# A change to a kernel

A Trainium2 kernel in Tile for eight cores. Each change is traced through the code before it is run; then its result is given, and at the end why.

## The inputs

From the reference program:

~~~python
kernel_name = 'mk_flamingo_gated_d1_seqx_r4_95759a'
_drawn_inputs = setup_float32
def setup_float32(seed: int=0):
    np.random.seed(seed)
    _w = jnp.asarray
    def _rec_inputs():
        import jax
        import jax.numpy as jnp
        _rk = jax.random.key(0)
        x = 7.22e-05 + 1 * jax.random.normal(jax.random.fold_in(_rk, 1), (16, 128, 512), jnp.float32)
        _lenS = 128 - jax.random.randint(jax.random.fold_in(_rk, 7), (16,), 0, max(1, 128 // 4) + 1, jnp.int32)
        _lenS2 = 128 - jax.random.randint(jax.random.fold_in(_rk, 8), (16,), 0, max(1, 128 // 4) + 1, jnp.int32)
        _ctx_2048P = jax.random.normal(jax.random.fold_in(_rk, 11), (16, 16, 512), jnp.float32)
        _ctx_2048c = jax.random.dirichlet(jax.random.fold_in(_rk, 511), 0.3 * jnp.ones((16,), jnp.float32), (16, 128))
        _ctx_2048t = jnp.einsum('bsk,bkd->bsd', _ctx_2048c, _ctx_2048P)
        _ctx_2048t = _ctx_2048t * jax.lax.rsqrt(jnp.mean(jnp.square(_ctx_2048t)) + 1e-12) * 0.953939
        ctx_2048 = 4.13588e-05 + 0.999923 * (_ctx_2048t + 0.3 * jax.random.normal(jax.random.fold_in(_rk, 611), (16, 128, 512), jnp.float32))
        _g = jax.random.normal(jax.random.fold_in(_rk, 9001), (2, 1), jnp.float32)
        _g = jnp.sign(_g) * jnp.maximum(jnp.abs(_g), 1.0) + (_g == 0) * 1.0
        g_xattn = _g[0]
        g_ffn = _g[1]
        return (x, ctx_2048, g_xattn, g_ffn)
    x, ctx_2048, g_xattn, g_ffn = _rec_inputs()
    def _L0_xattn_setup():
        import jax, jax.numpy as jnp
        import numpy as np
        N_HEAD = 8
        key = jax.random.key(0)
        k1, k2, k3 = jax.random.split(key, 3)
        b, d, m = (4, 256, 512)
        c, n = (256, 512)
        q = jax.random.normal(k1, (b, d, m), dtype=jnp.float32)
        k = jax.random.normal(k2, (d // d * b, d, n), dtype=jnp.float32).reshape(b, d, n)
        v = jax.random.normal(k3, (b, c, n), dtype=jnp.float32)
        return {'q': q, 'k': k, 'v': v}
    _L0_xattn_all = _L0_xattn_setup()
    _L0_xattn_in = {k: v for k, v in _L0_xattn_all.items() if k in ()}
    del _L0_xattn_all
    def _L0_ffn_setup():
        import jax, jax.numpy as jnp
        import numpy as np
        B, S, H, E = (4, 512, 512, 8)
        key = jax.random.key(0)
        k_x, k_wg, k_w, k_b = jax.random.split(key, 4)
        x = jax.random.normal(k_x, (B, S, H), dtype=jnp.float32)
        wg = jax.random.normal(k_wg, (H, E), dtype=jnp.float32) * (1.0 / np.sqrt(H))
        W = jax.random.normal(k_w, (E, H, H), dtype=jnp.float32) * (1.0 / np.sqrt(H))
        b = jax.random.normal(k_b, (E, H), dtype=jnp.float32) * 0.01
        return {'x': x, 'wg': wg, 'W': W, 'b': b}
    _L0_ffn_all = _L0_ffn_setup()
    _L0_ffn_in = {k: v for k, v in _L0_ffn_all.items() if k in ('wg', 'W', 'b')}
    del _L0_ffn_all
    return {'x': x, 'ctx_2048': ctx_2048, 'g_xattn': g_xattn, 'g_ffn': g_ffn, 'L0_ffn_wg': _L0_ffn_in['wg'], 'L0_ffn_W': _L0_ffn_in['W'], 'L0_ffn_b': _L0_ffn_in['b']}
def setup_float32(seed=0):
    import zlib
    import numpy as np
    out = dict(_drawn_inputs(seed))
    spreads = {}
    factors = {'L0_ffn_b': 8.0}
    for name, (base, spread) in spreads.items():
        noise = np.random.default_rng([zlib.crc32(name.encode()), seed]).standard_normal(out[name].shape)
        drawn = base * np.exp(spread * noise) if base else spread * noise
        out[name] = jnp.asarray(drawn.astype(out[name].dtype))
    for name, factor in factors.items():
        out[name] = (out[name] * factor).astype(out[name].dtype)
    return out
def setup_inputs():
    return {k: jnp.asarray(v).astype(jnp.bfloat16) for k, v in setup_float32(0).items()}
~~~

## The kernel

This version passes the check below.

~~~python
import concourse.bass as bass
from concourse import mybir
from concourse.masks import make_identity
ALU = mybir.AluOpType
ACTF = mybir.ActivationFunctionType
AX = mybir.AxisListType
BF = mybir.dt.bfloat16
F32 = mybir.dt.float32
U32 = mybir.dt.uint32
GROUPS = [list(range(8))]
SHARD = ("core_a", "core_b", "hbm")
def input_shard_spec():
    return {
        "x": (SHARD, None, None),
        "ctx_2048": (SHARD, None, None),
        "L0_ffn_W": (SHARD, None, None),
    }
def kernel(tc, ins, outs):
    nc = tc.nc
    x, ctx = ins["x"], ins["ctx_2048"]
    W, wg, bias = ins["L0_ffn_W"], ins["L0_ffn_wg"], ins["L0_ffn_b"]
    gx, gf = ins["g_xattn"], ins["g_ffn"]
    out = outs[0]
    V, G, S, T = nc.vector, nc.gpsimd, nc.scalar, nc.tensor
    with (
        tc.sbuf_pool(name="const", bufs=1) as cp,
        tc.sbuf_pool(name="work", bufs=2) as wp,
        tc.sbuf_pool(name="probs", bufs=3) as pp,
        tc.psum_pool(name="ps_s", bufs=2) as pss,
        tc.psum_pool(name="ps_a", bufs=1) as psa,
        tc.psum_pool(name="ps_x", bufs=1) as psx,
    ):
        x0 = [cp.tile([128, 512], BF, name=f"x0{b}") for b in range(2)]
        kk = [cp.tile([128, 512], BF, name=f"kk{b}") for b in range(2)]
        wsb = cp.tile([128, 4, 512], BF, name="wsb")
        wgs = cp.tile([128, 4, 8], BF, name="wgs")
        bsb = cp.tile([40, 512], BF, name="bsb")
        th_in = cp.tile([128, 2], BF, name="th_in")
        th = cp.tile([128, 2], F32, name="th")
        nc.sync.dma_start(out=x0[0][:], in_=x[0])
        S.dma_start(out=kk[0][:], in_=ctx[0])
        nc.sync.dma_start(out=wsb[:], in_=W[0].rearrange("(c p) h -> p c h", p=128))
        S.dma_start(out=x0[1][:], in_=x[1])
        S.dma_start(out=kk[1][:], in_=ctx[1])
        nc.sync.dma_start(out=wgs[:], in_=wg.rearrange("(c p) e -> p c e", p=128))
        nc.sync.dma_start(out=bsb[32:40, :], in_=bias[:, :])
        nc.sync.dma_start(out=th_in[:, 0:1], in_=gx[None, :].to_broadcast([128, 1]))
        xT = [cp.tile([128, 4, 128], BF, name=f"xT{b}") for b in range(2)]
        vT = [cp.tile([128, 4, 8, 17], BF, name=f"vT{b}") for b in range(2)]
        qh = [[cp.tile([128, 512], BF, name=f"qh{b}{h}") for h in range(8)] for b in range(2)]
        dummy = cp.tile([128, 1], F32, name="dummy")
        wm = cp.tile([128, 512], BF, name="wm")
        hidx = cp.tile([128, 8], mybir.dt.int32, name="hidx")
        hshr = cp.tile([128, 8], mybir.dt.int32, name="hshr")
        hmask = cp.tile([128, 8], F32, name="hmask")
        nhalf = cp.tile([128, 1], F32, name="nhalf")
        ident = cp.tile([128, 128], BF, name="ident")
        avg = cp.tile([128, 128], BF, name="avg")
        iota8 = cp.tile([128, 8], F32, name="iota8")
        def consts():
            V.memset(dummy[:], 0.0)
            S.activation(dummy[:], dummy[:], ACTF.Exp)
            V.memset(wm[:], 0.0)
            G.iota(hidx[:], pattern=[[-16, 8]], base=0, channel_multiplier=1)
            G.memset(nhalf[:], -0.5)
            make_identity(nc, ident[:])
            for b in range(2):
                V.memset(vT[b][:, :, :, 16:17], 1.0)
            V.memset(avg[:], 1.0 / 512)
            V.tensor_scalar(hshr[:], hidx[:], 4, None, ALU.arith_shift_right)
            V.tensor_scalar(hmask[:], hshr[:], 0, None, ALU.is_equal)
        def consts2():
            G.iota(
                iota8[:], pattern=[[1, 8]], base=0, channel_multiplier=0, allow_small_or_imprecise_dtypes=True
            )
            G.dma_start(out=th_in[:, 1:2], in_=gf[None, :].to_broadcast([128, 1]))
        def rstd_of(dst, var_ap, n):
            ve = wp.tile([128, 1], F32, name="ve")
            V.tensor_scalar(ve[:n], var_ap, 1e-5, None, ALU.add)
            G.tensor_tensor(dst, ve[:n], nhalf[:n], ALU.pow)
        stat = {}
        def prep(b):
            st = wp.tile([128, 6], F32, name="bnst")
            V.bn_stats(st[:], x0[b][:])
            ag = cp.tile([128, 2], F32, name=f"bnag{b}")
            V.bn_aggr(ag[:], st[:])
            rs = wp.tile([128, 1], F32, name="rs")
            rstd_of(rs[:], ag[:, 1:2], 128)
            rm = cp.tile([128, 8], F32, name=f"rm{b}")
            V.tensor_scalar(rm[:], hmask[:], rs[:], None, ALU.mult)
            stat[b] = (ag, rm)
        def prep_q(b, h):
            ag, rm = stat[b]
            V.tensor_scalar(qh[b][h][:], x0[b][:], ag[:, 0:1], rm[:, h : h + 1], ALU.subtract, ALU.mult)
        def tr_v(b):
            tv = psx.tile([128, 4, 128], BF, name="xx")
            for c in range(4):
                T.transpose(tv[:, c], kk[b][:, c * 128 : (c + 1) * 128], ident[:])
            V.tensor_copy(vT[b][:, :, :, 0:16], tv[:].rearrange("p c (h r) -> p c h r", h=8))
        def tr_x(b):
            tx = psx.tile([128, 4, 128], BF, name="xx")
            for c in range(4):
                T.transpose(tx[:, c], x0[b][:, c * 128 : (c + 1) * 128], ident[:])
            V.tensor_copy(xT[b][:], tx[:])
        wT = cp.tile([128, 4, 512], BF, name="wT")
        wall = cp.tile([128, 8, 2048], BF, name="wall")
        def w_tr(c):
            tw = psx.tile([128, 512], BF, name="xx")
            for o in range(4):
                T.transpose(tw[:, o * 128 : (o + 1) * 128], wsb[:, o, c * 128 : (c + 1) * 128], ident[:])
            V.tensor_copy(wT[:, c], tw[:])
        def w_gather():
            with tc.collective(replica_groups=GROUPS, shared_outs=[wall[:]], sems=1) as cc:
                inc = cc.remote_dma_broadcast_einops(
                    wall[:], wT[:].rearrange("p c o -> p (c o)"), remote_sem=cc.sems[0], repeat="R p f -> S p R f"
                )
                cc.wait_inc(cc.sems[0], inc, acquire=[wall[:]])
        items = [(g, j, c) for g in range(4) for j in range(4) for c in range(4)]
        units, i = [], 0
        while i < 64:
            units.append(items[i : i + 3])
            i += 3
        acc = {}
        def qk_exp(u):
            its = units[u]
            n = 3
            sp = pss.tile([128, n, 512], F32, name="s")
            for k, (g, j, c) in enumerate(its):
                b, h = g // 2, g % 2 * 4 + j
                T.matmul(
                    sp[:, k], lhsT=kk[b][:, c * 128 : (c + 1) * 128], rhs=qh[b][h][:], start=True, stop=True,
                )
            pr = pp.tile([128, n, 512], BF, name="p")
            S.activation(pr[:, : len(its)], sp[:, : len(its)], ACTF.Exp, scale=0.25)
            return pr
        def pv(pr, k, g, j, c):
            b, h = g // 2, g % 2 * 4 + j
            if c == 0 and j == 0:
                acc[g] = psa.tile([128, 4, 4, 17], F32, name="acc")
            for mc in range(4):
                T.matmul(
                    acc[g][:, mc, j], lhsT=pr[:, k, mc * 128 : (mc + 1) * 128], rhs=vT[b][:, c, h],
                    start=(c == 0 and j == 0 and mc == 0), stop=(c == 3 and j == 3 and mc == 3),
                    skip_group_check=True,
                )
        def act_tiles(nm, dt):
            return [cp.tile([128, 4, 128], dt, name=f"{nm}{b}") for b in range(2)]
        x1T, x1b = act_tiles("x1T", F32), act_tiles("x1b", BF)
        xh, xl, sq = act_tiles("xh", BF), act_tiles("xl", BF), act_tiles("sq", BF)
        def part(t, p):
            return t[:, :, 64 * p : 64 * p + 64].rearrange("p a (j r) -> p a j r", j=4)
        def post_attn(g):
            b, p = g // 2, g % 2
            a = acc[g]
            rec = wp.tile([128, 4, 4], F32, name="rec")
            V.reciprocal(rec[:], a[:, :, :, 16])
            at = wp.tile([128, 4, 4, 16], F32, name="at")
            V.scalar_tensor_tensor(
                at[:].rearrange("p a j r -> p (a j) r"), a[:, :, :, 0:16].rearrange("p a j r -> p (a j) r"),
                th[:, 0:1], rec[:].rearrange("p a j -> p (a j)").unsqueeze(2).to_broadcast([128, 16, 16]),
                ALU.mult, ALU.mult,
            )
            V.tensor_tensor(part(x1T[b], p), at[:], part(xT[b], p), ALU.add)
            V.tensor_copy(part(x1b[b], p), part(x1T[b], p))
        def center(g):
            b, p = g // 2, g % 2
            m = psx.tile([128, 4, 16], F32, name="xx")
            for mc in range(4):
                T.matmul(m[:], lhsT=avg[:], rhs=part(x1b[b], p)[:, mc], start=mc == 0, stop=mc == 3)
            xc = wp.tile([128, 4, 4, 16], F32, name="xc")
            V.tensor_tensor(xc[:], part(x1T[b], p), m[:].unsqueeze(1).to_broadcast([128, 4, 4, 16]), ALU.subtract)
            V.tensor_copy(part(xh[b], p), xc[:])
            V.tensor_tensor(part(xl[b], p), xc[:], part(xh[b], p), ALU.subtract)
            V.tensor_tensor(part(sq[b], p), part(xh[b], p), part(xh[b], p), ALU.mult)
        def ffn(b):
            n = 128
            tail = b == 1
            center(2 * b + 1)
            yield 120, 1900 + 300 * tail, False
            lg = psx.tile([n, 9], F32, name="xx")
            for mc in range(4):
                T.matmul(lg[:, 8:9], lhsT=sq[b][:, mc], rhs=avg[:, 0:1], start=mc == 0, stop=False, skip_group_check=True)
                T.matmul(lg[:, 0:8], lhsT=xh[b][:, mc], rhs=wgs[:, mc], start=False, stop=False, skip_group_check=True)
            for mc in range(4):
                T.matmul(lg[:, 0:8], lhsT=xl[b][:, mc], rhs=wgs[:, mc], start=False, stop=mc == 3, skip_group_check=True)
            rs = wp.tile([n, 1], F32, name="rs2")
            rstd_of(rs[:], lg[:, 8:9], n)
            ls = wp.tile([n, 8], F32, name="ls")
            V.tensor_copy(ls[:], lg[:, 0:8])
            mx = wp.tile([n, 8], F32, name="mx")
            V.max(mx[:], ls[:])
            nm = wp.tile([n, 1], F32, name="nm")
            V.tensor_scalar(nm[:], mx[:, 0:1], rs[:], -1.0, ALU.mult, ALU.mult)
            mi = wp.tile([n, 8], U32, name="mi")
            V.max_index(mi[:], mx[:], ls[:])
            mif = wp.tile([n, 1], F32, name="mif")
            V.tensor_copy(mif[:], mi[:, 0:1])
            oh = wp.tile([n, 8], F32, name="oh")
            V.tensor_scalar(oh[:], iota8[:n], mif[:], th[:n, 1:2], ALU.is_equal, ALU.mult)
            yield 220, 1300, ACTS
            ex = wp.tile([n, 8], F32, name="ex")
            sm = wp.tile([n, 1], F32, name="sm")
            S.activation(ex[:], ls[:], ACTF.Exp, bias=nm[:], scale=rs[:], accum_out=sm[:])
            rc = wp.tile([n, 1], F32, name="rc")
            V.reciprocal(rc[:], sm[:])
            cc = wp.tile([n, 40], BF, name="cc")
            V.memset(cc[:, 8:32], 0.0)
            V.tensor_scalar(cc[:, 0:8], oh[:], rc[:], rs[:], ALU.mult, ALU.mult)
            V.tensor_scalar(cc[:, 32:40], oh[:], rc[:], None, ALU.mult)
            yield 0, 1500, False
            xm = wp.tile([128, 8, 4, n], BF, name="xm")
            def masks(h):
                mp = psx.tile([128, 4, n], F32, name="xx")
                for e in range(4):
                    T.matmul(
                        mp[:, e], lhsT=cc[:, h * 4 + e : h * 4 + e + 1].to_broadcast([n, 128]), rhs=ident[:],
                        start=True, stop=True,
                    )
                ms = wp.tile([128, 4, n], BF, name="ms")
                if tail:
                    S.copy(ms[:], mp[:])
                else:
                    V.tensor_copy(ms[:], mp[:])
                for e in range(4):
                    V.tensor_tensor(
                        xm[:, h * 4 + e], xh[b][:], ms[:, e].unsqueeze(1).to_broadcast([128, 4, n]), ALU.mult
                    )
            masks(0)
            yield 300, 1100 + 900 * (1 - tail), False
            masks(1)
            yield 300, (300 if tail else 1e6), True
            ov = out.rearrange("(r b) t f -> b t r f", b=2)[b]
            free = pss.tile([128, 3, 512], F32, name="s")
            os = [free[:, 0, 0:256], free[:, 1, 0:256]]
            for k, o in enumerate(os):
                lo, f = 256 * k, 256
                for mc in range(2):
                    T.matmul(
                        o[:, mc * 128 : mc * 128 + 128], lhsT=x1b[b][:, 2 * k + mc], rhs=ident[:],
                        start=mc == 0, stop=False, skip_group_check=True,
                    )
                yield 130, 0, True
                for e in range(8):
                    if k == 0 and e == 5:
                        ct = psx.tile([40, n], BF, name="xx")
                        T.transpose(ct[:], cc[:], ident[:n, :n])
                        cs = wp.tile([40, n], BF, name="cs")
                        V.tensor_copy(cs[:], ct[:])
                    for mc in range(4):
                        T.matmul(
                            o[:, 0:f], lhsT=xm[:, e, mc], rhs=wall[:, e, mc * 512 + lo : mc * 512 + lo + f],
                            start=False, stop=False, skip_group_check=True,
                        )
                        if mc % 2:
                            yield 300, 0, True
                T.matmul(
                    o[:, 0:f], lhsT=cs[32:40], rhs=bsb[32:40, lo : lo + f], start=False, stop=True,
                    skip_group_check=True,
                )
                y = cp.tile([128, f], BF, name=f"y{b}{k}")
                if tail:
                    S.copy(y[:, 0:128], o[:, 0:128])
                    V.tensor_copy(y[:, 128:f], o[:, 128:f])
                else:
                    V.tensor_copy(y[:], o[:, 0:f])
                ev = cp.tile([128, 8, f], BF, name=f"ev{b}{k}")
                with tc.collective(replica_groups=GROUPS, shared_outs=[ev[:]], sems=1) as cc2:
                    inc = cc2.remote_dma_broadcast_einops(
                        ev[:], y[:], remote_sem=cc2.sems[0], repeat="R p f -> S p R f"
                    )
                    cc2.wait_inc(cc2.sems[0], inc, acquire=[ev[:]])
                nc.sync.dma_start(out=ov[:, :, lo : lo + f], in_=ev[:])
                yield 250, 0, True
            yield 0, 0, True
        ACTS = "acts"
        class Task:
            def __init__(self, gen, ready, bulk=False):
                self.gen, self.ready, self.bulk = gen, ready, bulk
        def once(fn, cost):
            fn()
            yield cost, 0, False
        back = []
        def step_back(t, bulk_ok, act_ok=True):
            for task in sorted(back, key=lambda q: q.bulk is True):
                if task.ready > t or (task.bulk is True and not bulk_ok) or (task.bulk is ACTS and not act_ok):
                    continue
                try:
                    cost, delay, task.bulk = next(task.gen)
                except StopIteration:
                    back.remove(task)
                    return 0.0
                task.ready = t + cost + delay
                return cost
            return None
        PE, ACT, DVE, POOL = (
            mybir.EngineType.PE, mybir.EngineType.Activation, mybir.EngineType.DVE, mybir.EngineType.Pool,
        )
        nu = len(units)
        prs, pend, exp_end = {}, [], {}
        state = {"pe": 0.0, "hold": 0.0}
        def add(fn, cost, ready):
            back.append(Task(once(fn, cost), ready, True))
        def qk_step(u):
            prs[u] = qk_exp(u)
            state["pe"] += 266 * len(units[u])
            exp_end[u] = max(exp_end.get(u - 1, 0.0), state["pe"] + 200) + len(units[u]) * 427 + 50
        def pv_step():
            while pend:
                pr, k, it = pend[0]
                if it[1] == 0 and it[2] == 0 and state["pe"] < state["hold"]:
                    break
                pend.pop(0)
                pv(pr, k, *it)
                state["pe"] += 100
                if it[1] == 3 and it[2] == 3:
                    g = it[0]
                    post_attn(g)
                    state["hold"] = state["pe"] + 800
                    if g % 2 == 0:
                        back.append(Task(once(lambda: center(g), 150), state["pe"] + (1800 if g == 0 else 6000)))
                    else:
                        back.append(Task(ffn(g // 2), state["pe"] + (1700 if g == 1 else 2400)))
        def settle():
            while back:
                for task in back:
                    task.ready = 0.0
                state["pe"] += step_back(state["pe"], True)
        def fill(until, least):
            n = 0
            while True:
                c = step_back(state["pe"], state["pe"] + 100 < until or n < least)
                if c is None:
                    if state["pe"] + 100 >= until:
                        break
                    state["pe"] += 50
                else:
                    n += c > 0
                    state["pe"] += c
        done_q = set()
        def need_q(u):
            for g, j, c in units[u] if u < nu else []:
                if (g // 2, g % 2 * 4 + j) not in done_q:
                    done_q.add((g // 2, g % 2 * 4 + j))
                    prep_q(g // 2, g % 2 * 4 + j)
        def heat(n):
            warm = psx.tile([128, 512], F32, name="xx")
            for _ in range(n):
                T.matmul(warm[:], lhsT=wm[:, 0:128], rhs=wm[:], start=True, stop=True)
        def unit_step(u):
            if u > 0:
                bulk = False
                fill(exp_end.get(u - 1, exp_end[min(u - 1, nu - 1)]), 1 if bulk else 0)
                state["pe"] = max(state["pe"], exp_end[u - 1] + 150 if u <= nu else 0)
            need_q(u + 3)
            if u + 1 < nu:
                qk_step(u + 1)
            state["pe"] += step_back(state["pe"], False, False) or 0.0
            if u == 4:
                S.activation(th[:], th_in[:], ACTF.Tanh)
            if 1 <= u <= nu:
                pend.extend((prs[u - 1], k, it) for k, it in enumerate(units[u - 1]))
            pv_step()
        def w_chain():
            for c in range(4):
                w_tr(c)
                yield 430, 700, True
            w_gather()
            yield 0, 0, True
        with tc.manual_schedule(engines={PE, ACT, DVE, POOL}):
            consts()
            heat(6)
            prep(0)
            need_q(0)
            tr_v(0)
            heat(4)
            qk_step(0)
            need_q(1)
            need_q(2)
            unit_step(0)
            consts2()
            back.append(Task(w_chain(), 0, True))
            add(lambda: tr_x(0), 300, 4500)
            for u in range(1, 6):
                unit_step(u)
                if u == 2:
                    prep(1)
            settle()
        with tc.manual_schedule(engines={PE, ACT}):
            add(lambda: tr_v(1), 300, 8000)
            add(lambda: tr_x(1), 300, 10000)
            for u in range(6, nu + 1):
                unit_step(u)
            while pend:
                state["pe"] = max(state["pe"], state["hold"])
                pv_step()
            for task in back:
                task.ready = min(task.ready, state["pe"] + 3000)
                if task.bulk is True:
                    task.ready = 0.0
            while back:
                c = step_back(state["pe"], True)
                state["pe"] += 50 if c is None else c
~~~

## The check

Each version is built for the chip and then run in the instruction-level simulator with its race detector on. The run must end, and the outputs must be finite and agree with the reference within bounds. A version can fail by a data race, a semaphore race, a deadlock, NaN or inf, wrong values, a read of memory that it has not written, or a refusal by the build. The simulator fills memory that was never written with NaN and refuses most reads of bytes that still belong to an earlier tile. Tile gives a tile its slot at its first write; tiles of one tag take their slots in the order in which the code first writes them, while other ready work may be reordered; a deadlock over slots is found when the kernel is built. The race detector takes semaphore waits and drains, with what follows from them, as order. Queue order serves between TensorE's matmuls and transposes, except in the row-tile case below; on another engine it does not order a compute instruction's write after an earlier compute instruction's read, whatever the distance. It also counts as data races, when nothing orders them, two engines on one PSUM bank and 32-partition quadrant, reads included; two matmuls from different row tiles of one tiling mode into one bank and quadrant; and two Pool instructions in which different Q7 cores both read or both write the same 16 partitions, the cores being counted from each operand's start partition. A wait on an engine's compute instruction covers its earlier compute instructions. Most reads of SBUF or PSUM bytes last written under another tensor's name are refused, padding included.

## Change 1, to the kernel above

~~~diff
--- before.py
+++ after.py
@@ -176,7 +176,7 @@
             n = 128
             tail = b == 1
             center(2 * b + 1)
-            yield 120, 1900 + 300 * tail, False
+            yield 120, 1900 + 600 * tail, False
             lg = psx.tile([n, 9], F32, name="xx")
             for mc in range(4):
                 T.matmul(lg[:, 8:9], lhsT=sq[b][:, mc], rhs=avg[:, 0:1], start=mc == 0, stop=False, skip_group_check=True)
@@ -197,7 +197,7 @@
             V.tensor_copy(mif[:], mi[:, 0:1])
             oh = wp.tile([n, 8], F32, name="oh")
             V.tensor_scalar(oh[:], iota8[:n], mif[:], th[:n, 1:2], ALU.is_equal, ALU.mult)
-            yield 220, 1300, ACTS
+            yield 220, 1300 + 300 * tail, ACTS
             ex = wp.tile([n, 8], F32, name="ex")
             sm = wp.tile([n, 1], F32, name="sm")
             S.activation(ex[:], ls[:], ACTF.Exp, bias=nm[:], scale=rs[:], accum_out=sm[:])
@@ -207,7 +207,7 @@
             V.memset(cc[:, 8:32], 0.0)
             V.tensor_scalar(cc[:, 0:8], oh[:], rc[:], rs[:], ALU.mult, ALU.mult)
             V.tensor_scalar(cc[:, 32:40], oh[:], rc[:], None, ALU.mult)
-            yield 0, 1500, False
+            yield 0, 1500 + 200 * tail, False
             xm = wp.tile([128, 8, 4, n], BF, name="xm")
             def masks(h):
                 mp = psx.tile([128, 4, n], F32, name="xx")
@@ -298,8 +298,6 @@
         nu = len(units)
         prs, pend, exp_end = {}, [], {}
         state = {"pe": 0.0, "hold": 0.0}
-        def add(fn, cost, ready):
-            back.append(Task(once(fn, cost), ready, True))
         def qk_step(u):
             prs[u] = qk_exp(u)
             state["pe"] += 266 * len(units[u])
@@ -319,12 +317,7 @@
                     if g % 2 == 0:
                         back.append(Task(once(lambda: center(g), 150), state["pe"] + (1800 if g == 0 else 6000)))
                     else:
-                        back.append(Task(ffn(g // 2), state["pe"] + (1700 if g == 1 else 2400)))
-        def settle():
-            while back:
-                for task in back:
-                    task.ready = 0.0
-                state["pe"] += step_back(state["pe"], True)
+                        back.append(Task(ffn(g // 2), state["pe"] + (1700 if g == 1 else 4000)))
         def fill(until, least):
             n = 0
             while True:
@@ -343,9 +336,9 @@
                     done_q.add((g // 2, g % 2 * 4 + j))
                     prep_q(g // 2, g % 2 * 4 + j)
         def heat(n):
-            warm = psx.tile([128, 512], F32, name="xx")
+            warm = pss.tile([128, 3, 512], F32, name="s")
             for _ in range(n):
-                T.matmul(warm[:], lhsT=wm[:, 0:128], rhs=wm[:], start=True, stop=True)
+                T.matmul(warm[:, 0], lhsT=wm[:, 0:128], rhs=wm[:], start=True, stop=True)
         def unit_step(u):
             if u > 0:
                 bulk = False
@@ -354,18 +347,24 @@
             need_q(u + 3)
             if u + 1 < nu:
                 qk_step(u + 1)
+            for fn in plan.get(u, ()):
+                fn()
+                state["pe"] += 280
             state["pe"] += step_back(state["pe"], False, False) or 0.0
             if u == 4:
                 S.activation(th[:], th_in[:], ACTF.Tanh)
             if 1 <= u <= nu:
                 pend.extend((prs[u - 1], k, it) for k, it in enumerate(units[u - 1]))
             pv_step()
-        def w_chain():
-            for c in range(4):
-                w_tr(c)
-                yield 430, 700, True
-            w_gather()
-            yield 0, 0, True
+        plan = {
+            1: [lambda: w_tr(0)],
+            2: [lambda: w_tr(1)],
+            3: [lambda: w_tr(2)],
+            4: [lambda: w_tr(3), w_gather],
+            5: [lambda: tr_x(0)],
+            8: [lambda: tr_v(1)],
+            9: [lambda: tr_x(1)],
+        }
         with tc.manual_schedule(engines={PE, ACT, DVE, POOL}):
             consts()
             heat(6)
@@ -378,23 +377,17 @@
             need_q(2)
             unit_step(0)
             consts2()
-            back.append(Task(w_chain(), 0, True))
-            add(lambda: tr_x(0), 300, 4500)
             for u in range(1, 6):
                 unit_step(u)
                 if u == 2:
                     prep(1)
-            settle()
         with tc.manual_schedule(engines={PE, ACT}):
-            add(lambda: tr_v(1), 300, 8000)
-            add(lambda: tr_x(1), 300, 10000)
             for u in range(6, nu + 1):
                 unit_step(u)
             while pend:
                 state["pe"] = max(state["pe"], state["hold"])
                 pv_step()
             for task in back:
-                task.ready = min(task.ready, state["pe"] + 3000)
                 if task.bulk is True:
                     task.ready = 0.0
             while back:
~~~

### Trace

1. The diff, hunk by hunk.
 - `ffn`: three yields gain delays for `tail`; these are pacing numbers only.
 - `add` is deleted; it queued `Task(once(...), ready, True)`.
 - `ffn` for g=3 becomes ready at pe+4000 instead of pe+2400; `settle` is deleted.
 - `heat` moves from `psx` tag "xx" to `pss` tag "s", a `[128, 3, 512]` F32 tile, writing `warm[:, 0]`.
 - `unit_step` calls the functions of `plan.get(u)` after `qk_step(u + 1)`; `w_chain` is replaced by the `plan` dict (w_tr 0..3, w_gather, tr_x(0), tr_v(1), tr_x(1)).
 - The task queueing and `settle()` are dropped from the two blocks.
 - The cap `min(task.ready, pe + 3000)` is dropped at the end.

2. Names. Do calls to `add`, `settle` or `w_chain` survive? The after-version removes both uses in the first block and both in the second, and `center` is queued with `back.append(Task(once(...)))`, where `once` remains. `plan` is assigned in `kernel` after `unit_step` is defined but before `unit_step(0)` is called, so the closure finds it. The lambdas hold literal indices, so no late-binding error arises.

3. `heat` in tag "s". PSUM: "s" takes 3 banks x 2 = 6, acc 4*4*17*4 = 1088 bytes is one bank, and "xx" is one bank: 8 in all, unchanged. `warm[:, 0]` is 512 fp32 in one bank, legal for one matmul. heat(6) takes slot 0, heat(4) slot 1, qk_step(0) slot 0, qk_step(1) slot 1. Only TensorE writes `warm` and nothing reads it; the Trainium skill states that matmuls start and complete in program order, so the reuse is ordered. Both qk tiles begin with `start=True, stop=True` per bank, and the exp reads only `sp[:, : len(its)]`, all written. No stale byte is reached. `wm` is memset in `consts()` before heat.

4. First block, u = 0..5. `back` is now empty throughout: items 0..15 form g=0, item 15 sits in unit 5, and unit 5 enters `pend` at unit_step(6). So `settle` would have had nothing to settle. With `back` empty, `step_back` returns None; `fill` adds 50 until pe+100 reaches `until` and breaks; `or 0.0` guards the addition. It terminates.

5. Producers before readers.
 - wT: w_tr(c) writes `wT[:, c]` at u=1,2,3,4, and `w_gather` follows w_tr(3) in the u=4 list, so all four slices precede the broadcast.
 - xT[0]: u=5; post_attn(0) reads it at unit_step(6).
 - vT[1]: u=8; the first g=2 item is 32, in unit 10, used by pv at unit_step(11).
 - xT[1]: u=9; post_attn(2) comes with item 47, unit 15, at unit_step(16).
 - th: Tanh at u=4, first read at u=6.
 - `stat[1]` is made after u=2; the first prep_q of batch 1 is need_q(10) at u=7.

 All reads come after their writes in code order, so Tile sees each dependence.

6. Tag "xx", one slot. Could a tile be held across a yield while a new one is demanded by an earlier PE instruction? tr_v, tr_x, w_tr, m, lg, mp and ct are each written and fully read between two yields: for example lg is read by `rstd_of(rs[:], lg[:, 8:9], n)` and `V.tensor_copy(ls[:], lg[:, 0:8])` before the next `yield`. Whatever interleaving the clock produces, the readers precede the next tile in code order. With DVE unmanaged in block two, the readers still depend only on earlier work. No cycle closes through "xx".

7. Tags "p" (3 slots) and "s" (2) with the changed clock. A cycle needs qk(u+3) ahead of pv(u-2), since qk(u+3) needs exp(u+1), which needs the p slot of u-2. Only the `hold` break defers pv. After item 15 at unit_step(6), pe is about exp_end[5]+1048 and hold about +1848. At unit_step(7), pe rises to exp_end[6]+150, about exp_end[5]+1481, and then by 798 in qk_step: about 2279, past hold. Items 16 and 17 are then consumed; exp(8) waits on p5, but qk(8) does not, so PE reaches those pv's. The plan at u=8 and u=9 adds 280 outside the window u=6,7. Item 31 at unit_step(11) gives hold +1948, below 2279.

8. Item 47 is last in unit 15 (unit_step(16)). If a 300-cost step precedes it, P may reach about +1548 while the next unit starts at +1481; then pe = P+798 against hold P+800, so item 48 could be deferred by one step. Does that deadlock? Unit 16 then drains at unit_step(18): qk(19) needs only exp(17), whose p slot is that of unit 14, already consumed; exp(19) waits on p16, drained right after on PE. One deferral is safe, and two cannot happen since a further unit adds over 1000.

9. The w_gather position. In the first block the Pool order is the pow of prep(1), issued after u=2, then the collective at u=4. Nothing that peers need lies behind a local wait on their result; all cores run the same order. `wall` is first read by ffn(0)'s output phase. The collective's internals are not printed; its call text is unchanged.

10. The ending. `center(2)` is ready at pe16+6000; ffn(1) is created at unit_step(22), six steps and well over 2000 later, with +4000, so `sq[1]`, `xh[1]`, `xl[1]` halves p=0 are traced before `lg` reads them. center(0) (pe6+1800) likewise precedes ffn(0) (pe11+1700). For ffn(0), its 1e6 wait is cleared by `task.ready = 0.0` when bulk is True; its own delays total about 8400 from unit 11, reached before the last unit. Were it not, `pe += 50` would still reach 1e6 in Python, finitely.

11. Two ffn generators together: the `free` tiles are two "s" slots, with every qk tile already read by its exp. The wp tags `cc`, `xm`, `cs`, `ls`, `rs2`, `nm` and `oh` have one tile per batch and two slots, so interleaving needs no third. ffn(0)'s remaining output is about 10360, against about 12140 until ffn(1)'s output; its collectives come first, each with its own semaphore and `ev`.

12. Values: the accumulation flags are untouched. Each bank in acc, lg and o still opens with its one `start`, and no other group interleaves in those banks, since each holds a live tile of its own.

13. Forecast. Nothing found fails. The riskiest new access is heat's write into the "s" slots that qk reuses, closed by PE program order and by qk's `start=True, stop=True`; the next is the p-slot deferral, closed by the `hold` arithmetic. A pass is expected.

Verdict before the run: it passes the check (chance of passing: 92 in 100).

### Result

The version passed the check.

## Why change 1 passed

A near version read memory that it had not written, or went out of bounds:

~~~text
concourse.bass_interp.WorkerFailure: Worker process crashed during simulation: 1 (exit code 1), 2 (exit code 1), 3 (exit code 1), 4 (exit code 1), 5 (exit code 1), 6 (exit code 1), 7 (exit code 1), 8 (exit code 1)
Worker 1 raised RuntimeError: Attempt to read data for sbuf tensor xT0_129 (id: 15) accessed memory that's uninitialized
(The other workers' errors are in this exception's `raised`, and on stderr.)
~~~

From that version to this one:

~~~diff
--- before.py
+++ after.py
@@ -299,6 +299,4 @@
         prs, pend, exp_end = {}, [], {}
         state = {"pe": 0.0, "hold": 0.0}
-        def add(fn, cost, ready):
-            back.append(Task(once(fn, cost), ready, True))
         def qk_step(u):
             prs[u] = qk_exp(u)
@@ -350,4 +348,7 @@
             if u + 1 < nu:
                 qk_step(u + 1)
+            for fn in plan.get(u, ()):
+                fn()
+                state["pe"] += 280
             state["pe"] += step_back(state["pe"], False, False) or 0.0
             if u == 4:
@@ -356,10 +357,13 @@
                 pend.extend((prs[u - 1], k, it) for k, it in enumerate(units[u - 1]))
             pv_step()
-        def w_chain():
-            for c in range(4):
-                w_tr(c)
-                yield 430, 700, True
-            w_gather()
-            yield 0, 0, True
+        plan = {
+            1: [lambda: w_tr(0)],
+            2: [lambda: w_tr(1)],
+            3: [lambda: w_tr(2)],
+            4: [lambda: w_tr(3), w_gather],
+            5: [lambda: tr_x(0)],
+            8: [lambda: tr_v(1)],
+            9: [lambda: tr_x(1)],
+        }
         with tc.manual_schedule(engines={PE, ACT, DVE, POOL}):
             consts()
@@ -374,6 +378,4 @@
             unit_step(0)
             consts2()
-            back.append(Task(w_chain(), 0, True))
-            add(lambda: tr_x(0), 300, 4500)
             for u in range(1, 6):
                 unit_step(u)
@@ -381,6 +383,4 @@
                     prep(1)
         with tc.manual_schedule(engines={PE, ACT}):
-            add(lambda: tr_v(1), 300, 8000)
-            add(lambda: tr_x(1), 300, 10000)
             for u in range(6, nu + 1):
                 unit_step(u)
~~~

The easiest place to break is `tr_x(0)`, the only writer of `xT[0]`. `post_attn(0)` reads it when item 15 is consumed in `unit_step(6)`. The entry `5: [lambda: tr_x(0)]`, run by `for fn in plan.get(u, ()):` before `pv_step()`, writes it a step earlier, whatever the modelled clock says.

The near version queued it with `add(lambda: tr_x(0), 300, 4500)`, a bulk task. `fill` runs bulk only while `state["pe"] + 100 < until`. Recounted there: unit 1 leaves pe at 2479+798+300 = 3577 and `exp_end[1]` is 3660, so 3677 misses it. Later units end at `exp_end[u-1]`+1248 against +1331, and 1348 misses too. Only one `w_chain` step ran, and `tr_x(0)` had not run when `post_attn(0)` was traced. The message, uninitialized `xT0_129`, names that tile; the only line that reads it is the one with `part(xT[b], p)` in `post_attn`.

The original kernel queued it the same way, but `settle()` emptied `back` at the end of the first block.

The rule comes from the code and the message: Tile orders a read after a write only if the write is traced earlier.

The trace in hindsight. Step 5 decided it: "xT[0]: u=5; post_attn(0) reads it at unit_step(6)". Step 7 is false in its numbers: "about exp_end[5]+1048 and hold about +1848" and "about 2279" leave out the 280s that `plan` adds. Recounted, `exp_end[5]` is 8984, pe after item 15 is 10547 (+1563), hold 11347 (+2363), and after `qk_step(8)` pe is 11548 (+2564). The margin over hold is 201, not 431; items 16 and 17 still go. Step 5's "used by pv at unit_step(11)" is one step early: item 32 opens g=2, and the hold that item 31 has just set defers it to `unit_step(12)`, which only widens the gap after `tr_v(1)`. Step 2's "both uses in the first block" are three: `w_chain()`, `add(...)` and `settle()`. Step 9 left the collective's internals open, as it said. The pass settles its doubt and step 8's about deferral, for the simulator; the chip is not run.

To carry over. When producers move between a slack-driven queue and fixed steps, and the call that drains the queue goes, count whether each producer is traced before the first reader of its tile.
